# Step loop of the pooling stage: PSUM bank clearing, walk tables and readiness waits redistributed over the tensor, scalar and vector engines

A Trainium2 kernel in raw Bass, reviewed for correctness before it was run.

## The reference

~~~python
import numpy as np
import jax
import jax.numpy as jnp
def _softmax(x, axis=-1):
    return jax.nn.softmax(x, axis=axis)
def _gelu(x):
    return jax.nn.gelu(x, approximate=True)
def _silu(x):
    return jax.nn.silu(x)
def _sigmoid(x):
    return jax.nn.sigmoid(x)
def _layernorm(x, axis=-1, eps=1e-05):
    m = jnp.mean(x, axis=axis, keepdims=True)
    v = jnp.var(x, axis=axis, keepdims=True)
    return (x - m) / jnp.sqrt(v + eps)
def _scatter_add(tgt, idx, src, axis=0):
    return tgt.at[idx].add(src)
def _segment_sum(src, seg, n):
    return jax.ops.segment_sum(src, seg, n)
kernel_name = 'mk_gnn_preln_d1_gnn_r32_5e6e5a'
def setup_inputs(seed: int=0):
    np.random.seed(seed)
    _w = jnp.asarray
    def _rec_inputs():
        import jax
        import jax.numpy as jnp
        _gk = jax.random.key(seed)
        x = -0.0003713 + 1 * jax.random.normal(jax.random.fold_in(_gk, 1), (50000, 256), jnp.float32)
        src = jax.random.randint(jax.random.fold_in(_gk, 2), (25000,), 0, 50000, jnp.int32)
        dst = jnp.minimum((50000 * jax.random.uniform(jax.random.fold_in(_gk, 3), (25000,)) ** 2.0).astype(jnp.int32), 49999)
        _o = jnp.argsort(dst, stable=True)
        src = src[_o]
        dst = dst[_o]
        edge_attr_256 = -6.47781e-05 + 0.999943 * jax.random.normal(jax.random.fold_in(_gk, 12), (25000, 256), jnp.float32)
        return (x, src, dst, edge_attr_256)
    x, src, dst, edge_attr_256 = _rec_inputs()
    def _L0_gnn_setup():
        import jax, jax.numpy as jnp
        import numpy as np
        N_NODES = 50000
        N_EDGES = 25000
        DIM2 = 256
        N_TYPES = 256
        N_HEADS = 4
        TEMP = 1.0
        key = jax.random.key(seed)
        ks = jax.random.split(key, 8)
        src_embedding = jax.random.normal(ks[0], (N_NODES, DIM2), jnp.float32)
        edge_embedding = jax.random.normal(ks[1], (N_EDGES, DIM2), jnp.float32)
        src_idx = jax.random.randint(ks[2], (N_EDGES,), 0, N_NODES)
        dst_idx = jax.random.randint(ks[3], (N_EDGES,), 0, N_NODES)
        W_fc = jax.random.normal(ks[4], (N_TYPES, DIM2), jnp.float32) / np.sqrt(DIM2)
        b_fc = jnp.zeros((N_TYPES,), jnp.float32)
        Q = jax.random.normal(ks[5], (N_HEADS, N_TYPES), jnp.float32) / np.sqrt(N_TYPES)
        Wg = jax.random.normal(ks[6], (N_HEADS, N_TYPES), jnp.float32) / np.sqrt(N_TYPES)
        bg = jnp.zeros((N_HEADS,), jnp.float32)
        return {'src_embedding': src_embedding, 'edge_embedding': edge_embedding, 'W_fc': W_fc, 'b_fc': b_fc, 'Q': Q, 'Wg': Wg, 'bg': bg, 'src_idx': src_idx, 'dst_idx': dst_idx}
    _L0_gnn_all = _L0_gnn_setup()
    _L0_gnn_in = {k: v for k, v in _L0_gnn_all.items() if k in ('W_fc', 'b_fc', 'Q', 'Wg', 'bg')}
    del _L0_gnn_all
    return {'x': x, 'src': src, 'dst': dst, 'edge_attr_256': edge_attr_256, 'L0_gnn_W_fc': _L0_gnn_in['W_fc'], 'L0_gnn_b_fc': _L0_gnn_in['b_fc'], 'L0_gnn_Q': _L0_gnn_in['Q'], 'L0_gnn_Wg': _L0_gnn_in['Wg'], 'L0_gnn_bg': _L0_gnn_in['bg']}
def reference(x, src, dst, edge_attr_256, L0_gnn_W_fc, L0_gnn_b_fc, L0_gnn_Q, L0_gnn_Wg, L0_gnn_bg):
    import jax
    import jax.numpy as jnp
    def _L0_gnn_ref(src_embedding, edge_embedding, W_fc, b_fc, Q, Wg, bg, src_idx, dst_idx):
        import jax, jax.numpy as jnp
        import numpy as np
        N_NODES = 50000
        N_EDGES = 25000
        DIM2 = 256
        N_TYPES = 256
        N_HEADS = 4
        TEMP = 1.0
        msg = jax.nn.relu(src_embedding[src_idx] + edge_embedding)
        p = msg @ W_fc.T + b_fc
        scores = p @ Q.T / TEMP
        smax = jax.ops.segment_max(scores, dst_idx, num_segments=N_NODES)
        smax = jnp.where(jnp.isfinite(smax), smax, 0.0)
        w = jnp.exp(scores - smax[dst_idx])
        denom = jax.ops.segment_sum(w, dst_idx, num_segments=N_NODES)
        alpha = w / jnp.maximum(denom[dst_idx], 1e-09)
        pooled = jnp.stack([jax.ops.segment_sum(alpha[:, h:h + 1] * p, dst_idx, num_segments=N_NODES) for h in range(N_HEADS)], axis=1)
        deg = jax.ops.segment_sum(jnp.ones((p.shape[0],), p.dtype), dst_idx, num_segments=N_NODES)
        mean_p = jax.ops.segment_sum(p, dst_idx, num_segments=N_NODES) / jnp.maximum(deg, 1.0)[:, None]
        gate = jax.nn.softmax(mean_p @ Wg.T + bg, axis=-1)
        predict = jax.nn.sigmoid(jnp.einsum('nh,nht->nt', gate, pooled))
        return predict
    h = jnp.maximum(_layernorm(x, axis=-1), 0.0)
    x = x + _L0_gnn_ref(h, edge_attr_256, L0_gnn_W_fc, L0_gnn_b_fc, L0_gnn_Q, L0_gnn_Wg, L0_gnn_bg, src, dst)
    return x
_drawn_inputs = setup_inputs
def setup_inputs(seed=0):
    import zlib
    import numpy as np
    out = dict(_drawn_inputs(seed))
    spreads = {'L0_gnn_b_fc': (0.0, 0.737), 'L0_gnn_bg': (0.0, 0.8)}
    factors = {'L0_gnn_Q': 6.237, 'L0_gnn_Wg': 8.0}
    for name, (base, spread) in spreads.items():
        noise = np.random.default_rng([zlib.crc32(name.encode()), seed]).standard_normal(out[name].shape)
        drawn = base * np.exp(spread * noise) if base else spread * noise
        out[name] = jnp.asarray(drawn.astype(out[name].dtype))
    for name, factor in factors.items():
        out[name] = (out[name] * factor).astype(out[name].dtype)
    return out
~~~

## The kernel before

This version passed the check below.

Parts that the change does not touch are left out, as marked.

~~~python
from contextlib import ExitStack
import concourse.bass as bass
from concourse import mybir
F32 = mybir.dt.float32
I32 = mybir.dt.int32
ALU = mybir.AluOpType
ACT = mybir.ActivationFunctionType
AX = mybir.AxisListType
P = 128
BIG = 1.0e30
LN_EPS = 1e-5
BODY = 16
LEAD = 6
LAG = 4
UNROLL = 8
def gnn_layer(nc, x, src, dst, edge_attr, w_fc, b_fc, q_w, g_w, b_g, out):
    N, D = x.shape
    E = src.shape[0]
    T = w_fc.shape[0]
    H = q_w.shape[0]
    K = 2 * H
    C = 2 * H + 1
    KD, KT = D // P, T // P
    TILES = -(-E // P)
    LAST = E - (TILES - 1) * P
    BLK = -(-TILES // P)
    TP = BLK * P
    NODES = -(-N // P)
    STEPS = TILES + NODES
    PAD = 1 << 16
    SHIFT = P.bit_length() - 1
    NT = T + K
    assert BLK == 2 and KD == 2 and KT == 2 and N < PAD and H == 4
    BODIES = TILES // BODY
    SPLIT = 8
    RING = SPLIT * BODY - LAG
    STAGE = 8
    SPILL = TILES - RING
    assert RING % 4 == 0 and SPILL % 4 == 0 and SPILL <= RING and (RING + LAG) % BODY == 0
    GROUP = 4
    GROUPS = -(-NODES // GROUP)
    FULL = N // (GROUP * P)
    assert GROUPS == FULL + 1 and FULL % 2 == 1
    LAST_WHOLE = (N - FULL * GROUP * P) // P
    LOOPED = (FULL - 3) // 4 * 4
    XS, YS = 4, 4
    assert FULL % 4 == 1 and LAST_WHOLE == 2 and N % P and LOOPED + 3 < FULL
    scratch = nc.dram_tensor("p_spill", [SPILL * P, T], F32).ap()
    with ExitStack() as ctx:
        def sb(name, shape, dt=F32):
            return ctx.enter_context(nc.sbuf_tensor(name, shape, dt))
        def sem(name):
            return ctx.enter_context(nc.semaphore(name))
        bank = ctx.enter_context(nc.psum_tensor("bank", [P, 8, 512], F32))
        p_keep = sb("p_keep", [P, RING + STAGE, T])
        arena = sb("arena", [P, 10240])
        logits = sb("logits", [P, TP, K])
        w_all = sb("w_all", [P, KD, NT])
        bias = sb("bias", [P, NT])
        ident = sb("ident", [P, P])
        ones = sb("ones", [P, P])
        zeros = sb("zeros", [1, P], mybir.dt.bfloat16)
        step_f = sb("step_f", [P, STEPS])
        sel = sb("sel", [P, BLK, STEPS])
        rel = sb("rel", [P, STEPS])
        wgt = sb("wgt", [P, STEPS])
        dst_f = sb("dst_f", [P, BLK, P])
        idx = sb("idx", [P, TP], I32)
        idx_slot = sb("idx_slot", [P, BODY], I32)
        spread = sb("spread", [P, 4, P])
        stats = sb("stats", [P, BODY, 6])
        mv = sb("mv", [P, BODY, 2])
        rstd = sb("rstd", [P, BODY])
        negmr = sb("negmr", [P, BODY])
        eps = sb("eps", [P, 1])
        bg_b = sb("bg_b", [P, H])
        tile_f = sb("tile_f", [P, BLK])
        tile_i = sb("tile_i", [P, BLK], I32)
        s_done = sb("s_done", [P, BLK])
        node_of = sb("node_of", [P, BLK])
        node_i = sb("node_i", [P, BLK], I32)
        walk = sb("walk", [1, STEPS + 1], I32)
        node_end = sb("node_end", [1, NODES + 1], I32)
        tile_end = sb("tile_end", [1, TP], I32)
        o = 0
        xg = arena[:, o:o + BODY * D].rearrange("p (t d) -> p t d", d=D); o += BODY * D
        ea = arena[:, o:o + BODY * D].rearrange("p (t d) -> p t d", d=D); o += BODY * D
        u = arena[:, o:o + 4 * D].rearrange("p (t d) -> p t d", d=D); o += 4 * D
        msg_t = arena[:, o:o + 4 * D].rearrange("p (t c e) -> p t c e", c=KD, e=P); o += 4 * D
        assert o <= 10240
        o = 0
        RW = BLK * P
        val = arena[:, o:o + C * RW].rearrange("p (k e) -> p k e", k=C); o += C * RW
        run = arena[:, o:o + C * RW].rearrange("p (k e) -> p k e", k=C); o += C * RW
        tot = arena[:, o:o + C * RW].rearrange("p (k e) -> p k e", k=C); o += C * RW
        flag = arena[:, o:o + 6 * RW].rearrange("p (k e) -> p k e", k=6); o += 6 * RW
        row_b = arena[0:C, o:o + 6 * (TP + 1)].rearrange("p (k t) -> p k t", k=6); o += 6 * (TP + 1)
        carry = arena[:, o:o + BLK * 2 * C].rearrange("p (b s k) -> p b s k", b=BLK, s=2); o += BLK * 2 * C
        assert o <= 10240
        row_a = logits[0:C, :, :].rearrange("p t k -> p (t k)")[:, 0:7 * (TP + 1)].rearrange("p (k t) -> p k t", k=7)
        ends = tot[:, 0, 0:BLK * 2 * C].rearrange("p (b s k) -> p b s k", b=BLK, s=2)
        xin = arena[:, 0:XS * GROUP * D].rearrange("p (s q d) -> p s q d", s=XS, q=GROUP)
# ... lines 103 to 127 left out
        tables_ready = sem("tables_ready")
        dve_step, pool_step = sem("dve_step"), sem("pool_step")
        idx_copied, idx_seen, stats_seen = sem("idx_copied"), sem("idx_seen"), sem("stats_seen")
        gathered = [sem(f"gathered{k}") for k in range(BODY)]
        ea_in = [sem(f"ea_in{k}") for k in range(4)]
        stats_done, mv_done = sem("stats_done"), sem("mv_done")
        std_done, rstd_done, norm_ready = sem("std_done"), sem("rstd_done"), sem("norm_ready")
        ln_done, added, turned, relu_done = sem("ln_done"), sem("added"), sem("turned"), sem("relu_done")
        multiplied, p_out, padded = sem("multiplied"), sem("p_out"), sem("padded")
        spilled = [sem("spilled0"), sem("spilled1")]
        rows_turned, ends_turned, carries_ready = sem("rows_turned"), sem("ends_turned"), sem("carries_ready")
        totals_ready, carries_turned = sem("totals_ready"), sem("carries_turned")
        diff_ready, exp_done = sem("diff_ready"), sem("exp_done")
        c_ready, wgt_summed, wgt_ready = sem("c_ready"), sem("wgt_summed"), sem("wgt_ready")
        spread_ready, stepped = sem("spread_ready"), sem("stepped")
        p_ready, reloaded = sem("p_ready"), sem("reloaded")
        sig_done, summed = sem("sig_done"), sem("summed")
        x_in = [sem(f"x_in{k}") for k in range(XS)]
        stored = [sem(f"stored{k}") for k in range(YS)]
        t0_late = [False]
        def stage1(eng, tick):
            for k in range(-LEAD, BODY):
                tick(0, k, True)
            for a, b in ((1, SPLIT), (SPLIT, BODIES - 1)):
                t0_late[0] = a == SPLIT
                with eng.Fori(a, b) as body:
                    t0 = body * BODY
                    for k in range(BODY):
                        tick(t0, k, False)
            for k in range((BODIES - 1) * BODY, TILES + LAG):
                tick(0, k, True)
        block = ctx.enter_context(nc.Block())
        @block.sync
        def _(sp):
            sp.wait_ge(pads_set, 2)
            for half in range(2):
                sp.sem_inc(spilled[half], 16)
            for dram, tile, done_ in ((src, src_i, src_in), (dst, dst_i, dst_in)):
                whole = (TILES - 1) * P
                sp.dma_start(tile[:, 0, :], dram[0:P * P].rearrange("(t e) -> t e", e=P)).then_inc(done_, 16)
                sp.dma_start(tile[0:TILES - 1 - P, 1, :],
                             dram[P * P:whole].rearrange("(t e) -> t e", e=P)).then_inc(done_, 16)
# ... lines 170 to 174 left out
            with nc.allow_non_contiguous_dma(reason="one column of biases, once"):
                sp.dma_start(b_col, b_fc.rearrange("(c p) -> p c", p=P)).then_inc(w_in, 16)
            sp.dma_start(bias[:, 0:T], b_fc.rearrange("(a n) -> a n", a=1).broadcast_to([P, T])).then_inc(w_in, 16)
            sp.dma_start(bg_b[:, :], b_g.rearrange("(a n) -> a n", a=1).broadcast_to([P, H])).then_inc(w_in, 16)
            ea_rows = edge_attr[0:(TILES - 1) * P, :].rearrange("(t p) d -> p t d", p=P)
            def load_ea(t0, quad, first=False):
                if not first:
                    sp.wait_ge(added, t0 + 4 * quad - BODY + 4)
                sp.dma_start(ea[:, 4 * (quad % 4):4 * (quad % 4) + 4, :],
                             ea_rows[:, bass.ds(t0 + 4 * quad, 4), :]).then_inc(ea_in[quad % 4], 16)
            for quad in range(4):
                load_ea(0, quad, True)
            with sp.Fori(1, SPLIT) as body:
                t0 = body * BODY
                for quad in range(4):
                    load_ea(t0, quad)
            def spill(n4, half):
                sp.wait_ge(p_out, RING + n4 + 4)
                sp.dma_start(scratch[bass.ds(n4 * P, 4 * P), :].rearrange("(t p) d -> p t d", p=P),
                             p_keep[:, RING + 4 * half:RING + 4 * half + 4, :]).then_inc(spilled[half], 16)
            with sp.Fori(SPLIT, BODIES) as body:
                t0 = body * BODY
# ... lines 197 to 212 left out
            with sp.Fori(0, SPILL, 1) as n:
                end = sp.value_load(tile_end[0:1, bass.ds(n, 1)], min_val=1, max_val=STEPS)
                sp.wait_ge(stepped, end)
                sp.dma_start(p_keep[:, bass.ds(n, 1), :].rearrange("p t d -> p (t d)"),
                             scratch[bass.ds(n * P, P), :]).then_inc(reloaded, 16)
                sp.wait_ge(reloaded, 16 * n + 16)
                sp.sem_inc(p_ready, 1)
        @block.gpsimd
        def _(pool):
            pool.memset(src_i, 0).then_inc(pads_set, 1)
            pool.memset(dst_i, PAD).then_inc(pads_set, 1)
            pool.memset(ident[:, :], 0.0).then_inc(pool_step, 1)
            pool.wait_ge(pool_step, 1)
            pool.affine_select(out=ident[:, :], in_=ident[:, :], compare_op=ALU.not_equal, fill=1.0, base=0,
                               pattern=[[-1, P]], channel_multiplier=1).then_inc(const_set, 1)
            pool.memset(ones[:, :], 1.0).then_inc(const_set, 1)
            pool.memset(zeros[:, :], 0.0).then_inc(const_set, 1)
            pool.iota(step_i, pattern=[[1, STEPS]], base=0, channel_multiplier=0).then_inc(const_set, 1)
            pool.iota(tile_i[:, :], pattern=[[P, BLK]], base=0, channel_multiplier=1).then_inc(const_set, 1)
            pool.memset(eps[:, :], LN_EPS).then_inc(const_set, 1)
            pool.memset(logits[:, TILES - 1:TP, :], 0.0).then_inc(const_set, 1)
            pool.wait_ge(idx_ready, 1)
            def gather(t0, k, n=P, first=False):
                if not first:
                    pool.wait_ge(ln_done, t0 + k - BODY + 1)
                pool.tensor_copy(idx_slot[:, k:k + 1], idx[:, bass.ds(t0 + k, 1)]).then_inc(idx_copied, 1)
                pool.wait_ge(idx_copied, t0 + k + 1)
                pool.sem_inc(idx_seen, 1)
                pool.indirect_dma_start(out=xg[0:n, k, :], out_offset=None, in_=x,
                                        in_offset=bass.IndirectOffsetOnAxis(ap=idx_slot[0:n, k:k + 1], axis=0),
                                        ).then_inc(gathered[k], 16)
            for k in range(BODY):
                gather(0, k, first=True)
            with pool.Fori(1, BODIES) as body:
                t0 = body * BODY
                for k in range(BODY):
                    gather(t0, k)
            for k in range(TILES - BODIES * BODY):
                gather(BODIES * BODY, k, LAST if BODIES * BODY + k == TILES - 1 else P)
            with pool.Fori(0, FULL // 4) as four:
                g0 = four * 4
                for slot in range(4):
                    pool.wait_ge(sig_done, 2 + g0 + slot + 1)
                    pool.wait_ge(x_in[slot], g0 * 4 + 16)
                    pool.tensor_tensor(yout[:, slot, :, :], yout[:, slot, :, :], xin[:, slot, :, :],
                                       ALU.add).then_inc(summed, 1)
            for g in range(FULL - FULL % 4, GROUPS):
                slot = g % 4
                pool.wait_ge(sig_done, 2 + g + (2 if g == FULL else 1))
                pool.wait_ge(x_in[slot], 16 * (g // 4) + 16 + (16 if g == FULL else 0))
                whole = GROUP if g < FULL else (N - g * GROUP * P) // P
                ins = pool.tensor_tensor(yout[:, slot, 0:whole, :], yout[:, slot, 0:whole, :],
                                         xin[:, slot, 0:whole, :], ALU.add)
                if g == FULL:
                    left = N % P
                    ins.then_inc(pool_step, 1)
                    pool.wait_ge(pool_step, 2)
                    ins = pool.tensor_tensor(yout[0:left, slot, whole, :], yout[0:left, slot, whole, :],
                                             xin[0:left, slot, whole, :], ALU.add)
                ins.then_inc(summed, 1)
        @block.scalar
        def _(act):
            def tick(t0, k, edge):
                t = t0 + k
                m = k % BODY
                if not edge or 0 <= t < TILES:
                    act.wait_ge(norm_ready, (t0 // 4) + k // 4 + 1)
                    if not edge or t >= 4:
                        act.wait_ge(turned, t - 4 + 1)
                    n = LAST if edge and t == TILES - 1 else P
                    nc.scalar.activation(u[0:n, k % 4, :], xg[0:n, m, :], ACT.Relu, bias=negmr[0:n, m:m + 1],
                                         scale=rstd[0:n, m:m + 1]).then_inc(ln_done, 1)
                if not edge or 1 <= t <= TILES:
                    b = (k - 1) % 2
                    n = LAST if edge and t == TILES else P
                    act.wait_ge(turned, t)
                    if not edge or t >= 5:
                        act.wait_ge(multiplied, t - 4)
                    nc.scalar.activation(msg_t[:, (k - 1) % 4, :, 0:n],
                                         bank[:, b, 0:D].rearrange("p (c e) -> p c e", c=KD)[:, :, 0:n],
                                         ACT.Relu).then_inc(relu_done, 1)
                if k % 4 == (3 - LEAD + 1) % 4:
                    q = t + LEAD - 4
                    if not edge or 0 <= q < TILES:
                        m4 = (k + LEAD - 4) % BODY
                        n = P
                        act.wait_ge(mv_done, q + 4)
                        nc.scalar.activation(rstd[:, m4:m4 + 4], mv[:, m4:m4 + 4, 1], ACT.Sqrt,
                                             bias=eps[:, 0:1]).then_inc(std_done, 1)
            act.wait_ge(const_set, 7)
            stage1(act, tick)
            act.wait_ge(diff_ready, 1)
            nc.scalar.activation(val[:, 0:H, :], val[:, 0:H, :], ACT.Exp).then_inc(exp_done, 1)
            act.wait_ge(diff_ready, 2)
            nc.scalar.activation(run[:, H:K, :], run[:, H:K, :], ACT.Exp).then_inc(exp_done, 1)
            act.wait_ge(tables_ready, 1)
            act.wait_ge(wgt_ready, 1)
            act.sem_inc(sig_done, 2)
            x_rows = x[0:FULL * GROUP * P, :].rearrange("(t p) d -> p t d", p=P)
            o_rows = out[0:FULL * GROUP * P, :].rearrange("(t p) d -> p t d", p=P)
            last_row = (FULL * GROUP + LAST_WHOLE) * P
            def load_x(g, slot):
                act.dma_start(xin[:, slot, :, :], x_rows[:, bass.ds(g * GROUP, GROUP), :]).then_inc(x_in[slot], 16)
            def load_last_x():
                slot = FULL % XS
                act.dma_start(xin[:, slot, 0:LAST_WHOLE, :],
                              x[FULL * GROUP * P:last_row, :].rearrange("(t p) d -> p t d", p=P)
                              ).then_inc(x_in[slot], 16)
                act.dma_start(xin[0:N % P, slot, LAST_WHOLE, :], x[last_row:N, :]).then_inc(x_in[slot], 16)
            def sigmoid(g, slot):
                end = act.value_load(node_end[0:1, bass.ds(g * GROUP + GROUP - 1, 1)], min_val=1, max_val=STEPS)
                act.wait_ge(stepped, end)
                b = GROUP * (slot % 2)
                nc.scalar.activation(yout[:, slot, :, :], bank[:, b:b + GROUP, 0:T], ACT.Sigmoid).then_inc(sig_done, 1)
            def store(g, slot):
                act.wait_ge(summed, g + 1)
                act.dma_start(o_rows[:, bass.ds(g * GROUP, GROUP), :], yout[:, slot, :, :]).then_inc(stored[slot], 16)
            for g in range(3):
                load_x(g, g)
            for g in range(4):
                sigmoid(g, g)
                if g:
                    store(g - 1, g - 1)
                load_x(g + 3, (g + 3) % 4)
            with act.Fori(1, LOOPED // 4) as four:
                g0 = four * 4
                for slot in range(4):
                    act.wait_ge(stored[slot], 4 * g0)
                    sigmoid(g0 + slot, slot)
                    store(g0 + slot - 1, (slot - 1) % 4)
                    load_x(g0 + slot + 3, (slot + 3) % 4)
            for g in range(LOOPED, FULL):
                slot = g % 4
                act.wait_ge(stored[slot], 16 * (g // 4))
                sigmoid(g, slot)
                store(g - 1, (g - 1) % 4)
# ... lines 349 to 352 left out
            slot = FULL % 4
            act.wait_ge(stored[slot], 16 * (FULL // 4))
            act.wait_ge(stepped, STEPS)
            b = GROUP * (slot % 2)
            nc.scalar.activation(yout[:, slot, 0:LAST_WHOLE, :], bank[:, b:b + LAST_WHOLE, 0:T],
                                 ACT.Sigmoid).then_inc(sig_done, 1)
            nc.scalar.activation(yout[0:N % P, slot, LAST_WHOLE, :], bank[0:N % P, b + LAST_WHOLE, 0:T],
                                 ACT.Sigmoid).then_inc(sig_done, 1)
            store(FULL - 1, (FULL - 1) % 4)
            act.wait_ge(summed, GROUPS)
            act.dma_start(out[FULL * GROUP * P:last_row, :].rearrange("(t p) d -> p t d", p=P),
                          yout[:, slot, 0:LAST_WHOLE, :]).then_inc(stored[slot], 16)
            act.dma_start(out[last_row:N, :], yout[0:N % P, slot, LAST_WHOLE, :]).then_inc(stored[slot], 16)
            for k in range(YS):
                act.wait_ge(stored[k], 16 * len(range(k, GROUPS, YS)) + (16 if k == slot else 0))
        @block.tensor
        def _(pe):
            pe.wait_ge(const_set, 7)
            pe.wait_ge(src_f32, 1)
            for b in range(BLK):
                last = nc.tensor.transpose(bank[:, 6, b * P:(b + 1) * P], src_f[:, b, :], ident[:, :])
            last.then_inc(src_turned, 1)
            pe.wait_ge(w_in, 96)
            for c in range(KD):
                for t in range(KT):
# ... lines 378 to 383 left out
            last.then_inc(qg_turned, 1)
            pe.wait_ge(q_t_ready, 1)
            pe.wait_ge(b_ready, 1)
            for c in range(KD + 1):
                for t in range(KT):
# ... lines 389 to 391 left out
            last.then_inc(wq_done, 1)
            def by_step(lhs, rhs, b0, s_sem, m=P, cols=STEPS):
                for n0 in range(0, cols, 512):
                    n1 = min(cols, n0 + 512)
# ... lines 396 to 398 left out
                last.then_inc(s_sem, 1)
            pe.wait_ge(done_ready, 1)
            by_step(lambda b: ones[:, :], lambda b, n0, n1: done[:, b, n0:n1], 0, i_summed)
            pe.wait_ge(sel_ready, 1)
            by_step(lambda b: dst_f[:, b, :], lambda b, n0, n1: sel[:, b, n0:n1], 2, rel_summed)
            pe.wait_ge(ended_ready, 1)
            by_step(lambda b: ones[:, :], lambda b, n0, n1: done[:, b, n0:n1], 0, end_summed, cols=NODES)
            for b in range(BLK):
                last = nc.tensor.transpose(bank[0:1, 6, b * P:(b + 1) * P], s_done[:, b:b + 1], ident[:, :])
            last.then_inc(end_summed, 1)
            pe.wait_ge(tables_ready, 1)
            def tick(t0, k, edge):
                t = t0 + k
                if not edge or 0 <= t < TILES:
                    n = LAST if edge and t == TILES - 1 else P
                    pe.wait_ge(added, t + 1)
                    if not edge or t >= 2:
                        pe.wait_ge(relu_done, t - 1)
                    for c in range(KD):
                        last = nc.tensor.transpose(bank[:, k % 2, c * P:c * P + n], u[0:n, k % 4, c * P:(c + 1) * P],
                                                   ident[0:n, 0:n])
                    last.then_inc(turned, 1)
                if not edge or 1 <= t <= TILES:
                    n = LAST if edge and t == TILES else P
                    pe.wait_ge(relu_done, t)
                    if not edge or t >= 5:
                        pe.wait_ge(p_out, t - 4)
                    for c in range(KD):
                        last = nc.tensor.matmul(bank[0:n, 2 + (k - 1) % 4, 0:NT], msg_t[:, (k - 1) % 4, c, 0:n],
                                                w_all[:, c, :], start=(c == 0), stop=(c == KD - 1))
                    last.then_inc(multiplied, 1)
            stage1(pe, tick)
            pe.wait_ge(p_out, TILES)
            for k in range(K):
                for b in range(BLK):
                    last = nc.tensor.transpose(bank[:, k // 2, (k % 2) * TP + b * P:(k % 2) * TP + (b + 1) * P],
                                               logits[:, b * P:(b + 1) * P, k], ident[:, :])
            last.then_inc(rows_turned, 1)
            def turn_ends(cols, m, count):
                pe.wait_ge(totals_ready, count)
                for side in range(2):
                    for b in range(BLK):
                        last = nc.tensor.transpose(bank[0:m, 5, side * TP + b * P:side * TP + (b + 1) * P],
                                                   cols(b, side), ident[:, :])
                last.then_inc(ends_turned, 1)
            def turn_carries(m, count):
                pe.wait_ge(carries_ready, count)
                for b in range(BLK):
                    for side in range(2):
                        o = (2 * b + side) * C
                        last = nc.tensor.transpose(bank[:, 4, o:o + m], row_b[0:m, 3 + side, b * P:(b + 1) * P],
                                                   ident[0:m, 0:m])
                last.then_inc(carries_turned, 1)
            edge_of = lambda b, side: b * P + (P - 1) * side
            turn_ends(lambda b, side: ends[:, b, side, :], C, 1)
            turn_ends(lambda b, side: tot[:, 0:H, edge_of(b, side)], H, 2)
            turn_carries(H, 1)
            turn_ends(lambda b, side: tot[:, 0:C, edge_of(b, side)], C, 3)
            turn_carries(C, 2)
            pe.wait_ge(c_ready, 1)
            by_step(lambda b: flag[:, 2, b * P:(b + 1) * P], lambda b, n0, n1: sel[:, b, n0:n1], 6, wgt_summed)
            def step(s, s_slot, code):
                j, slot, late = code >> 8, (code >> 1) & 127, code & 1
                pe.wait_ge(sig_done, ((j + 1) >> 2) + 1)
                nc.tensor.matmul(bank[:, bass.ds((j + 1) & 7, 1), 510:512], zeros[0:1, 0:P], zeros[0:1, 0:2],
                                 start=True, stop=True, skip_group_check=True)
                pe.wait_ge(spread_ready, s + 1)
                pe.wait_ge(p_ready, slot + late * RING + 1)
                nc.tensor.matmul(bank[:, bass.ds(j & 7, 1), 0:T], spread[:, s_slot, :],
                                 p_keep[:, bass.ds(slot, 1), :], start=False, stop=True,
                                 skip_group_check=True).then_inc(stepped, 1)
            def codes(s, n):
                return nc.values_load_multi_w_load_instructions(
                    walk[0:1, bass.ds(s, n)], engines=[pe.engine], min_val=0, max_val=NODES * 256 - 1)[1]
            pe.wait_ge(wgt_ready, 1)
            nc.tensor.matmul(bank[:, 0, 510:512], zeros[0:1, 0:P], zeros[0:1, 0:2], start=True, stop=True,
                             skip_group_check=True)
            with pe.Fori(0, STEPS // UNROLL) as n:
                s0 = n * UNROLL
                for k, code in enumerate(codes(s0, UNROLL)):
                    step(s0 + k, k % 4, code)
            s0 = STEPS - STEPS % UNROLL
            for k, code in enumerate(codes(s0, STEPS % UNROLL)):
                step(s0 + k, k % 4, code)
        @block.vector
        def _(dve):
            steps = [0]
            def then(ins):
                steps[0] += 1
                ins.then_inc(dve_step, 1)
                dve.wait_ge(dve_step, steps[0])
            v = nc.vector
            dve.wait_ge(const_set, 7)
            dve.wait_ge(src_in, 48)
            v.tensor_copy(src_f, src_i).then_inc(src_f32, 1)
            v.tensor_copy(step_f[:, :], step_i)
            v.tensor_copy(tile_f[:, :], tile_i[:, :])
            dve.wait_ge(dst_in, 48)
            then(v.tensor_copy(dst_f[:, :, :], dst_i))
            dve.wait_ge(src_turned, 1)
            v.tensor_copy(idx[:, :], bank[:, 6, 0:TP]).then_inc(idx_ready, 1)
            dve.wait_ge(w_in, 96)
            v.tensor_copy(b_rep, b_col.unsqueeze(2).broadcast_to([P, KT, P])).then_inc(b_ready, 1)
            dve.wait_ge(w_turned, 1)
            v.tensor_copy(w_all[:, :, 0:T], bank[:, 7, :].rearrange("p (c t) -> p c t", c=KD))
# ... lines 504 to 517 left out
            dve.wait_ge(i_summed, 1)
            v.tensor_copy(i_of[:, 0:512], bank[:, 0, :])
            then(v.tensor_copy(i_of[:, 512:STEPS], bank[:, 1, 0:STEPS - 512]))
            for b in range(BLK):
                ins = v.tensor_scalar(sel[:, b, :], i_of, tile_f[:, b:b + 1], None, ALU.is_equal)
            ins.then_inc(sel_ready, 1)
            for b in range(BLK):
                ins = v.tensor_scalar(done[:, b, 0:NODES], step_f[:, 0:NODES], node_of[:, b:b + 1], None, ALU.is_ge)
            ins.then_inc(ended_ready, 1)
            then(v.scalar_tensor_tensor(j_of[:, 0:STEPS], i_of, -1.0, step_f[:, :], ALU.mult, ALU.add))
            dve.wait_ge(rel_summed, 1)
            v.scalar_tensor_tensor(rel[:, 0:512], j_of[:, 0:512], -float(P), bank[:, 2, :], ALU.mult, ALU.add)
            then(v.scalar_tensor_tensor(rel[:, 512:STEPS], j_of[:, 512:STEPS], -float(P),
                                        bank[:, 3, 0:STEPS - 512], ALU.mult, ALU.add))
            r0, r1 = done[0:1, 0, 0:STEPS], done[0:1, 1, 0:STEPS]
            dve.wait_ge(end_summed, 2)
            first = rel_tmp[0:1, :]
            then(v.tensor_scalar(r0, i_of[0:1, :], float(TILES - 1), None, ALU.min))
            then(v.tensor_scalar(r1, r0, float(RING), None, ALU.is_ge))
            then(v.scalar_tensor_tensor(r0, r1, -float(RING), r0, ALU.mult, ALU.add))
            then(v.scalar_tensor_tensor(r0, j_of[0:1, 0:STEPS], 128.0, r0, ALU.mult, ALU.add))
            then(v.scalar_tensor_tensor(r0, r0, 2.0, r1, ALU.mult, ALU.add))
            v.tensor_copy(walk[0:1, 0:STEPS], r0)
            then(v.scalar_tensor_tensor(first[:, 0:NODES], bank[0:1, 0, 0:NODES], 1.0, step_f[0:1, 0:NODES],
                                        ALU.add, ALU.add))
            v.tensor_scalar(node_end[0:1, 0:NODES], first[:, 0:NODES], float(STEPS), None, ALU.min)
            then(v.tensor_scalar(tile_end[0:1, :], bank[0:1, 6, 0:TP], 1.0, float(STEPS), ALU.add, ALU.min))
            dve.sem_inc(tables_ready, 1)
            def tick(t0, k, edge):
                t = t0 + k
                n, m = t + LEAD, (k + LEAD) % BODY
                ahead = not edge or 0 <= n < TILES
                na = LAST if edge and n == TILES - 1 else P
                if ahead:
                    dve.wait_ge(gathered[m], (t0 if not edge else 0) + 16 * ((k + LEAD) // BODY) + 16)
                    v.bn_stats(stats[0:na, m, :], xg[0:na, m, :]).then_inc(stats_done, 1)
                if not edge or 0 <= t < TILES:
                    r = LAST if edge and t == TILES - 1 else P
                    q = (k // 4) % 4
                    dve.wait_ge(ln_done, t + 1)
                    more = 16 if edge and t >= BODIES * BODY else 0
                    dve.wait_ge(ea_in[q], (t0 if not edge else 0) + 16 * (k // BODY) + 16 + more)
                    v.tensor_tensor(u[0:r, k % 4, :], u[0:r, k % 4, :], ea[0:r, k % BODY, :],
                                    ALU.add).then_inc(added, 1)
                if not edge or LAG <= t < TILES + LAG:
                    e = t - LAG
# ... lines 564 to 566 left out
                    if late:
                        slot = RING + (k - LAG - RING) % STAGE
                        if not edge or e >= RING + STAGE:
                            w = (2 * t0 - 2 * SPLIT * BODY + 16 * (k // 8)) if not edge else 16 * ((e - RING) // 8)
                            w = w + 16
                            dve.wait_ge(spilled[(slot - RING) // 4], w)
                        to = p_keep[:, slot:slot + 1, :].rearrange("p t d -> p (t d)")
                        if r < P:
# ... lines 575 to 579 left out
                    v.tensor_tensor(logits[0:r, bass.ds(e, 1), :].rearrange("p t k -> p (t k)"), bank[0:r, b, T:NT],
                                    bias[0:r, T:NT], ALU.add)
                    v.tensor_tensor(to[0:r], bank[0:r, b, 0:T], bias[0:r, 0:T], ALU.add).then_inc(p_out, 1)
                if k % 4 == (3 - LEAD) % 4 and ahead:
                    dve.wait_ge(stats_done, n + 1)
# ... lines 585 to 588 left out
                if k % 4 == 3:
                    q = t + LEAD - 5
                    if not edge or 0 <= q < TILES:
# ... lines 592 to 596 left out
                        v.scalar_tensor_tensor(negmr[:, m4:m4 + 4], mv[:, m4:m4 + 4, 0], -1.0, rstd[:, m4:m4 + 4],
                                               ALU.mult, ALU.mult).then_inc(norm_ready, 1)
            stage1(dve, tick)
            same, same_next, end, in_first, in_last, neg = (flag[:, n, :] for n in range(6))
# ... lines 601 to 637 left out
            then(v.tensor_scalar(cneg, cont, 1.0, BIG, ALU.subtract, ALU.mult))
            def over_edges(k, ops, data0):
                for n in range(k):
                    ins = v.tensor_tensor_scan(run[:, n, :], data0, val[:, n, :], 0.0, *ops)
# ... lines 642 to 648 left out
                dve.sem_inc(totals_ready, 1)
            def over_tiles(k, ops, is_max, count):
                dve.wait_ge(ends_turned, count + 1)
                v.tensor_copy(first_v[0:k, 0:TP], bank[0:k, 5, 0:TP])
# ... lines 653 to 708 left out
            then(v.tensor_tensor(run[:, 0:2, :], run[:, H:H + 2, :], run[:, H + 2:K, :], ALU.add))
            then(v.tensor_tensor(run[:, 0, :], run[:, 0, :], run[:, 1, :], ALU.add))
            then(v.reciprocal(run[:, 0, :], run[:, 0, :]))
            then(v.tensor_tensor(tot[:, 0:2, :], tot[:, 0:2, :], tot[:, 2:4, :], ALU.add))
            then(v.tensor_tensor(tot[:, 0, :], tot[:, 0, :], tot[:, 1, :], ALU.add))
            then(v.tensor_tensor(flag[:, 2, :], tot[:, 0, :], run[:, 0, :], ALU.mult))
            dve.sem_inc(c_ready, 1)
            dve.wait_ge(wgt_summed, 1)
            v.tensor_copy(wgt[:, 0:512], bank[:, 6, :])
            then(v.tensor_copy(wgt[:, 512:STEPS], bank[:, 7, 0:STEPS - 512]))
            dve.sem_inc(wgt_ready, 1)
            def spread_out(s, slot, wait):
                if wait:
                    dve.wait_ge(stepped, s - 3)
                v.tensor_scalar(spread[:, slot, :], step_f[:, 0:P], rel[:, bass.ds(s, 1)], wgt[:, bass.ds(s, 1)],
                                ALU.is_equal, ALU.mult).then_inc(spread_ready, 1)
            for s in range(UNROLL):
                spread_out(s, s % 4, s >= 4)
            with dve.Fori(1, STEPS // UNROLL) as n:
                s0 = n * UNROLL
                for k in range(UNROLL):
                    spread_out(s0 + k, k % 4, True)
            for s in range(STEPS - STEPS % UNROLL, STEPS):
                spread_out(s, s % 4, True)
_INS = ['x', 'src', 'dst', 'edge_attr_256', 'L0_gnn_W_fc', 'L0_gnn_b_fc', 'L0_gnn_Q', 'L0_gnn_Wg', 'L0_gnn_bg']
_OUTS = [((50000, 256), 'float32')]
def kernel(**inputs):
    import numpy as _np
    import concourse.bacc as _bacc
    from concourse import mybir as _mybir
    from concourse.bass_utils import run_bass_kernel_spmd as _run
    nc = _bacc.Bacc("TRN2", target_bir_lowering=False, num_devices=1)
    arrays, args = {}, []
    for name in _INS:
        a = _np.ascontiguousarray(inputs[name])
        arrays[f"in_{name}_dram"] = a
        args.append(nc.dram_tensor(f"in_{name}_dram", a.shape, _mybir.dt.from_np(a.dtype), kind="ExternalInput").ap())
    for i, (shape, dtype) in enumerate(_OUTS):
        dt = _mybir.dt.from_np(_np.dtype(dtype))
        args.append(nc.dram_tensor(f"out_{i}_dram", shape, dt, kind="ExternalOutput").ap())
# ... lines 749 to 752 left out
~~~

## The change

The change lightens the tensor engine's loop over the 587 (edge tile, node block) steps. All eight banks are zeroed once by matmuls, and ScalarE writes zeros back after each group's sigmoid but the last, so every step is a single accumulating matmul. VectorE precomputes ready-made PSUM and `p_keep` element offsets (`walk_bank`, `walk_p`), replacing the packed code the tensor engine had to decode. The waits on `p_ready` and on a free bank move to VectorE, once per four steps through `need_p` and `need_bank`, and reach the tensor engine through `spread_ready`.

~~~diff
--- before.py
+++ after.py
@@ -29,8 +29,9 @@
     STEPS = TILES + NODES
     PAD = 1 << 16
     SHIFT = P.bit_length() - 1
     NT = T + K
+    FOURS = STEPS // 4
     assert BLK == 2 and KD == 2 and KT == 2 and N < PAD and H == 4
     BODIES = TILES // BODY
     SPLIT = 8
     RING = SPLIT * BODY - LAG
@@ -58,9 +59,9 @@
         w_all = sb("w_all", [P, KD, NT])
         bias = sb("bias", [P, NT])
         ident = sb("ident", [P, P])
         ones = sb("ones", [P, P])
-        zeros = sb("zeros", [1, P], mybir.dt.bfloat16)
+        zeros = sb("zeros", [P, T], mybir.dt.bfloat16)
         step_f = sb("step_f", [P, STEPS])
         sel = sb("sel", [P, BLK, STEPS])
         rel = sb("rel", [P, STEPS])
         wgt = sb("wgt", [P, STEPS])
@@ -78,11 +79,12 @@
         tile_i = sb("tile_i", [P, BLK], I32)
         s_done = sb("s_done", [P, BLK])
         node_of = sb("node_of", [P, BLK])
         node_i = sb("node_i", [P, BLK], I32)
-        walk = sb("walk", [1, STEPS + 1], I32)
-        node_end = sb("node_end", [1, NODES + 1], I32)
-        tile_end = sb("tile_end", [1, TP], I32)
+        by_s = sb("by_s", [P, STEPS], I32)
+        walk_bank, walk_p = by_s[0:1, :], by_s[32:33, :]
+        by_n = sb("by_n", [P, NODES + 1], I32)
+        tile_end, need_p, need_bank, node_end = (by_n[32 * n:32 * n + 1, :] for n in range(4))
         o = 0
         xg = arena[:, o:o + BODY * D].rearrange("p (t d) -> p t d", d=D); o += BODY * D
         ea = arena[:, o:o + BODY * D].rearrange("p (t d) -> p t d", d=D); o += BODY * D
         u = arena[:, o:o + 4 * D].rearrange("p (t d) -> p t d", d=D); o += 4 * D
@@ -140,9 +142,9 @@
         diff_ready, exp_done = sem("diff_ready"), sem("exp_done")
         c_ready, wgt_summed, wgt_ready = sem("c_ready"), sem("wgt_summed"), sem("wgt_ready")
         spread_ready, stepped = sem("spread_ready"), sem("stepped")
         p_ready, reloaded = sem("p_ready"), sem("reloaded")
-        sig_done, summed = sem("sig_done"), sem("summed")
+        sig_done, bank_zero, summed = sem("sig_done"), sem("bank_zero"), sem("summed")
         x_in = [sem(f"x_in{k}") for k in range(XS)]
         stored = [sem(f"stored{k}") for k in range(YS)]
         t0_late = [False]
         def stage1(eng, tick):
@@ -251,15 +253,15 @@
                 gather(BODIES * BODY, k, LAST if BODIES * BODY + k == TILES - 1 else P)
             with pool.Fori(0, FULL // 4) as four:
                 g0 = four * 4
                 for slot in range(4):
-                    pool.wait_ge(sig_done, 2 + g0 + slot + 1)
+                    pool.wait_ge(sig_done, g0 + slot + 1)
                     pool.wait_ge(x_in[slot], g0 * 4 + 16)
                     pool.tensor_tensor(yout[:, slot, :, :], yout[:, slot, :, :], xin[:, slot, :, :],
                                        ALU.add).then_inc(summed, 1)
             for g in range(FULL - FULL % 4, GROUPS):
                 slot = g % 4
-                pool.wait_ge(sig_done, 2 + g + (2 if g == FULL else 1))
+                pool.wait_ge(sig_done, g + (2 if g == FULL else 1))
                 pool.wait_ge(x_in[slot], 16 * (g // 4) + 16 + (16 if g == FULL else 0))
                 whole = GROUP if g < FULL else (N - g * GROUP * P) // P
                 ins = pool.tensor_tensor(yout[:, slot, 0:whole, :], yout[:, slot, 0:whole, :],
                                          xin[:, slot, 0:whole, :], ALU.add)
@@ -306,9 +308,9 @@
             act.wait_ge(diff_ready, 2)
             nc.scalar.activation(run[:, H:K, :], run[:, H:K, :], ACT.Exp).then_inc(exp_done, 1)
             act.wait_ge(tables_ready, 1)
             act.wait_ge(wgt_ready, 1)
-            act.sem_inc(sig_done, 2)
+            act.sem_inc(bank_zero, 2)
             x_rows = x[0:FULL * GROUP * P, :].rearrange("(t p) d -> p t d", p=P)
             o_rows = out[0:FULL * GROUP * P, :].rearrange("(t p) d -> p t d", p=P)
             last_row = (FULL * GROUP + LAST_WHOLE) * P
             def load_x(g, slot):
@@ -323,8 +325,10 @@
                 end = act.value_load(node_end[0:1, bass.ds(g * GROUP + GROUP - 1, 1)], min_val=1, max_val=STEPS)
                 act.wait_ge(stepped, end)
                 b = GROUP * (slot % 2)
                 nc.scalar.activation(yout[:, slot, :, :], bank[:, b:b + GROUP, 0:T], ACT.Sigmoid).then_inc(sig_done, 1)
+                nc.scalar.activation(bank[:, b:b + GROUP, 0:T], zeros[:, :].unsqueeze(1).broadcast_to([P, GROUP, T]),
+                                     ACT.Copy).then_inc(bank_zero, 1)
             def store(g, slot):
                 act.wait_ge(summed, g + 1)
                 act.dma_start(o_rows[:, bass.ds(g * GROUP, GROUP), :], yout[:, slot, :, :]).then_inc(stored[slot], 16)
             for g in range(3):
@@ -456,31 +460,22 @@
             turn_ends(lambda b, side: tot[:, 0:C, edge_of(b, side)], C, 3)
             turn_carries(C, 2)
             pe.wait_ge(c_ready, 1)
             by_step(lambda b: flag[:, 2, b * P:(b + 1) * P], lambda b, n0, n1: sel[:, b, n0:n1], 6, wgt_summed)
-            def step(s, s_slot, code):
-                j, slot, late = code >> 8, (code >> 1) & 127, code & 1
-                pe.wait_ge(sig_done, ((j + 1) >> 2) + 1)
-                nc.tensor.matmul(bank[:, bass.ds((j + 1) & 7, 1), 510:512], zeros[0:1, 0:P], zeros[0:1, 0:2],
-                                 start=True, stop=True, skip_group_check=True)
-                pe.wait_ge(spread_ready, s + 1)
-                pe.wait_ge(p_ready, slot + late * RING + 1)
-                nc.tensor.matmul(bank[:, bass.ds(j & 7, 1), 0:T], spread[:, s_slot, :],
-                                 p_keep[:, bass.ds(slot, 1), :], start=False, stop=True,
-                                 skip_group_check=True).then_inc(stepped, 1)
-            def codes(s, n):
-                return nc.values_load_multi_w_load_instructions(
-                    walk[0:1, bass.ds(s, n)], engines=[pe.engine], min_val=0, max_val=NODES * 256 - 1)[1]
+            banks, kept = bank[:, :, :].rearrange("p b n -> p (b n)"), p_keep[:, :, :].rearrange("p t d -> p (t d)")
+            def steps(s0, n):
+                load = lambda table, top: nc.values_load_multi_w_load_instructions(
+                    table[:, bass.ds(s0, n)], engines=[pe.engine], min_val=0, max_val=top)[1]
+                for k, (o, r) in enumerate(zip(load(walk_bank, 7 * 512), load(walk_p, (RING - 1) * T))):
+                    pe.wait_ge(spread_ready, s0 + k + 1)
+                    nc.tensor.matmul(banks[:, bass.ds(o, T)], spread[:, k % 4, :], kept[:, bass.ds(r, T)],
+                                     start=False, stop=True, skip_group_check=True).then_inc(stepped, 1)
             pe.wait_ge(wgt_ready, 1)
-            nc.tensor.matmul(bank[:, 0, 510:512], zeros[0:1, 0:P], zeros[0:1, 0:2], start=True, stop=True,
-                             skip_group_check=True)
+            for b in range(8):
+                nc.tensor.matmul(bank[:, b, 0:T], zeros[:, 0:P], zeros[:, 0:T], start=True, stop=True)
             with pe.Fori(0, STEPS // UNROLL) as n:
-                s0 = n * UNROLL
-                for k, code in enumerate(codes(s0, UNROLL)):
-                    step(s0 + k, k % 4, code)
-            s0 = STEPS - STEPS % UNROLL
-            for k, code in enumerate(codes(s0, STEPS % UNROLL)):
-                step(s0 + k, k % 4, code)
+                steps(n * UNROLL, UNROLL)
+            steps(STEPS - STEPS % UNROLL, STEPS % UNROLL)
         @block.vector
         def _(dve):
             steps = [0]
             def then(ins):
@@ -528,21 +523,24 @@
             dve.wait_ge(rel_summed, 1)
             v.scalar_tensor_tensor(rel[:, 0:512], j_of[:, 0:512], -float(P), bank[:, 2, :], ALU.mult, ALU.add)
             then(v.scalar_tensor_tensor(rel[:, 512:STEPS], j_of[:, 512:STEPS], -float(P),
                                         bank[:, 3, 0:STEPS - 512], ALU.mult, ALU.add))
-            r0, r1 = done[0:1, 0, 0:STEPS], done[0:1, 1, 0:STEPS]
             dve.wait_ge(end_summed, 2)
-            first = rel_tmp[0:1, :]
-            then(v.tensor_scalar(r0, i_of[0:1, :], float(TILES - 1), None, ALU.min))
-            then(v.tensor_scalar(r1, r0, float(RING), None, ALU.is_ge))
-            then(v.scalar_tensor_tensor(r0, r1, -float(RING), r0, ALU.mult, ALU.add))
-            then(v.scalar_tensor_tensor(r0, j_of[0:1, 0:STEPS], 128.0, r0, ALU.mult, ALU.add))
-            then(v.scalar_tensor_tensor(r0, r0, 2.0, r1, ALU.mult, ALU.add))
-            v.tensor_copy(walk[0:1, 0:STEPS], r0)
-            then(v.scalar_tensor_tensor(first[:, 0:NODES], bank[0:1, 0, 0:NODES], 1.0, step_f[0:1, 0:NODES],
+            tile, slot, j_int = done[:, 0, 0:STEPS], done[:, 1, 0:STEPS], rel_tmp.bitcast(I32)
+            then(v.tensor_copy(j_int, j_of[:, 0:STEPS]))
+            v.tensor_scalar(walk_bank, j_int[0:1, :], 7, 9, ALU.bitwise_and, ALU.logical_shift_left)
+            then(v.tensor_scalar(j_int[64:65, :], j_int[64:65, :], 2, None, ALU.logical_shift_right))
+            v.tensor_scalar(need_bank[:, 0:FOURS], j_int[64:65, 3:4 * FOURS:4], 1.0, None, ALU.add)
+            then(v.tensor_scalar(tile, i_of, float(TILES - 1), None, ALU.min))
+            v.tensor_scalar(need_p[:, 0:FOURS], tile[32:33, 3:4 * FOURS:4], 1.0, None, ALU.add)
+            then(v.tensor_scalar(slot, tile, float(RING), -float(RING), ALU.is_ge, ALU.mult))
+            then(v.tensor_tensor(slot, slot, tile, ALU.add))
+            v.tensor_scalar(walk_p, slot[32:33, :], float(T), None, ALU.mult)
+            node = rel_tmp[96:97, 0:NODES]
+            then(v.scalar_tensor_tensor(node, bank[96:97, 0, 0:NODES], 1.0, step_f[96:97, 0:NODES],
                                         ALU.add, ALU.add))
-            v.tensor_scalar(node_end[0:1, 0:NODES], first[:, 0:NODES], float(STEPS), None, ALU.min)
-            then(v.tensor_scalar(tile_end[0:1, :], bank[0:1, 6, 0:TP], 1.0, float(STEPS), ALU.add, ALU.min))
+            v.tensor_scalar(node_end[:, 0:NODES], node, float(STEPS), None, ALU.min)
+            then(v.tensor_scalar(tile_end[:, 0:TP], bank[0:1, 6, 0:TP], 1.0, float(STEPS), ALU.add, ALU.min))
             dve.sem_inc(tables_ready, 1)
             def tick(t0, k, edge):
                 t = t0 + k
                 n, m = t + LEAD, (k + LEAD) % BODY
@@ -721,15 +719,20 @@
                 if wait:
                     dve.wait_ge(stepped, s - 3)
                 v.tensor_scalar(spread[:, slot, :], step_f[:, 0:P], rel[:, bass.ds(s, 1)], wgt[:, bass.ds(s, 1)],
                                 ALU.is_equal, ALU.mult).then_inc(spread_ready, 1)
-            for s in range(UNROLL):
-                spread_out(s, s % 4, s >= 4)
-            with dve.Fori(1, STEPS // UNROLL) as n:
-                s0 = n * UNROLL
-                for k in range(UNROLL):
-                    spread_out(s0 + k, k % 4, True)
-            for s in range(STEPS - STEPS % UNROLL, STEPS):
+            for s in range(4):
+                spread_out(s, s, False)
+            with dve.Fori(1, FOURS) as n:
+                tiles = dve.value_load(need_p[:, bass.ds(n, 1)], min_val=1, max_val=TILES)
+                groups = dve.value_load(need_bank[:, bass.ds(n, 1)], min_val=1, max_val=GROUPS)
+                dve.wait_ge(p_ready, tiles)
+                dve.wait_ge(bank_zero, groups)
+                for k in range(4):
+                    spread_out(4 * n + k, k, True)
+            dve.wait_ge(p_ready, TILES)
+            dve.wait_ge(bank_zero, GROUPS)
+            for s in range(4 * FOURS, STEPS):
                 spread_out(s, s % 4, True)
 _INS = ['x', 'src', 'dst', 'edge_attr_256', 'L0_gnn_W_fc', 'L0_gnn_b_fc', 'L0_gnn_Q', 'L0_gnn_Wg', 'L0_gnn_bg']
 _OUTS = [((50000, 256), 'float32')]
 def kernel(**inputs):
~~~

## The check

The check is the build for the chip, then a run in the instruction-level simulator with its race detector on. The run must end, and the outputs must be finite and agree with the reference within bounds. The ways it can end:

A. it passes
B. a data race: two accesses to the same memory (SBUF, PSUM or DRAM) that nothing orders, a PSUM bank conflict among them
C. a semaphore race: a wait that different increments can meet, or an increment or clear that is not ordered with a wait and can change what the wait sees
D. deadlock or hang: instructions wait on each other for ever, whether the build finds the cycle, the simulator stops, or the run times out
E. NaN or inf turns up in an output or on the way
F. wrong values: finite, but they differ from the reference by more than the check allows
G. a read of memory that was never written or still holds another tile's data, or an access out of bounds
H. the build refuses the kernel: no space, an operand or instruction that the hardware rules do not allow, or a check of the builder such as low-precision accumulation
I. the chip stops the program with an error

## The review, before the run

Sizes: TILES 196, NODES 391, STEPS 587, RING 124, SPILL 72, FULL 97, GROUPS 98, FOURS 146.

**PSUM banks.** The eight zero matmuls (`start=True`, columns 0:T) run after `pe.wait_ge(wgt_ready, 1)`. By then DVE has copied banks 6 and 7 and everything earlier. They overwrite any NaN and set the written bits on columns 0:256. The Trainium skill's PSUM page says ScalarE writes leave those bits alone, so later `start=False` matmuls add onto the zeros from `ACT.Copy`. If the bits were clear, the first matmul would overwrite, with the same result.

**Bank reuse.** Group g uses the half that group g-2 used, so it needs `bank_zero` ≥ 2+(g-2)+1 = g+1. `need_bank` is (j>>2)+1 at step 4n+3, the largest j of the four, so it matches. ACT's Copy precedes `bank_zero`, DVE waits on it before spreading, and PE waits on `spread_ready`, so the order is transitive. The first four steps have j ≤ 3 and need only the initial zeroing. The total is 2+97 = 99 against a final wait of 98.

**Deadlock over batching.** If step 4n+3 is in group g, step 4n has j ≥ 4g-3. Block 4g-5, the last of group g-2, therefore ended before step 4n. Its `node_end` is at most 4n, which PE reaches with spreads already issued. For the tail, j at step 584 is at least 389, so `node_end[383]` ≤ 584 and group 95 can finish.

**p_ready.** The old wait was tile+1. `need_p` is tile+1 at step 4n+3, and tile never decreases. A reload of tile 124+m needs tile m finished, more than a hundred steps earlier. The last wait, 196, was already the old maximum. The initial grant lies in hidden SP lines that did not change. The first four steps read slots 0 to 3, ordered by `pe.wait_ge(p_out, TILES)`.

**sig_done.** The initial 2 is gone from both sides. Pool waits for g+1, then 99 at the end, against 97+2 increments. PE no longer waits on it.

**Spread slots.** `stepped ≥ s-3` still guards reuse. PE's `k % 4` agrees because 8n and 584 are multiples of four. `spread_ready` totals 587.

**Tables.** `3:4*FOURS:4` gives 146 entries ending at 583. `(j & 7) << 9` is at most 3584, and adding 256 stays within 4096. Slots are at most 123, so `walk_p` ≤ 31488. Each row's inputs and output share a start partition (0, 32, 64 or 96). `i_of`, `j_of`, `step_f` and the ones-matmul in bank 0 hold equal values on all partitions, so rows 32, 64 and 96 are valid. Every same-engine read after write has a `then` between; the bare writes are covered by the last `then` before `tables_ready`. `node` overwrites only partition 96 of `rel_tmp`, whose integer copy nobody reads there.

**Done buffer.** `tile` and `slot` now overwrite all partitions of `done`, after `dve.wait_ge(end_summed, 2)`, so PE has finished reading it.

**zeros.** It is memset whole by Pool; PE and ACT both wait for `const_set` 7. SBUF use falls slightly.

**Numerics.** Adding onto exact zero equals the old overwrite. Empty nodes still get sigmoid(0).

**Least trust.** In `sigmoid`, the Copy writes the banks that the preceding Sigmoid reads, with no semaphore between. This is a write after read on one in-order engine; the Trainium skill's PSUM page calls ScalarE's queue strict FIFO. The measured same-engine hazard in the VectorE page is a read after a write, so this order should hold, but a stricter detector could object.

Next come builder questions: `rel_tmp` must be exactly STEPS wide for the copy from `j_of[:, 0:STEPS]`, and its definition is hidden. PE now holds sixteen loaded registers per trip. `banks[:, bass.ds(o, T)]` cannot be shown statically to stay in one bank, although every real offset is a multiple of 512. Register loads now come from partitions 32, 64 and 96.

Chances: A 79%, B 7%, C 1%, D 2%, E 1%, F 3%, G 1%, H 5%, I 1%.

Forecast: A.

## The result

The version failed with a data race.

~~~text
RaceCondition: Single-core race (core 0)
WRITE(bank) without proper synchronization with prior op READ(bank) which is Activation instruction #447, but this WRITE is only synchronized with Activation instructions through #443.
Prior Instruction I-1260 : ACT Activation wait:S[stepped]>=R[Activation_tmp_load_by_n_1250] out=[dt.float32@arena_set+4096:[[10240, 128], [1, 1024]]] in=[dt.float32@bank_set:[[4096, 128], [512, 4], [1, 256]], 0, 1, 0] func=ActivationFunctionType.Sigmoid  update:S[sig_done]++1
Current Instruction I-1261 : ACT Activation out=[dt.float32@bank_set:[[4096, 128], [512, 4], [1, 256]]] in=[dt.bfloat16@zeros_set:[[256, 128], [0, 4], [1, 256]], 0, 1, 0] func=ActivationFunctionType.Copy  update:S[bank_zero]++1
~~~

## The repair

A later version passed the same check. Against the failing version:

~~~diff
--- before.py
+++ after.py
@@ -320,18 +320,19 @@
                 act.dma_start(xin[:, slot, 0:LAST_WHOLE, :],
                               x[FULL * GROUP * P:last_row, :].rearrange("(t p) d -> p t d", p=P)
                               ).then_inc(x_in[slot], 16)
                 act.dma_start(xin[0:N % P, slot, LAST_WHOLE, :], x[last_row:N, :]).then_inc(x_in[slot], 16)
             def sigmoid(g, slot):
                 end = act.value_load(node_end[0:1, bass.ds(g * GROUP + GROUP - 1, 1)], min_val=1, max_val=STEPS)
                 act.wait_ge(stepped, end)
                 b = GROUP * (slot % 2)
                 nc.scalar.activation(yout[:, slot, :, :], bank[:, b:b + GROUP, 0:T], ACT.Sigmoid).then_inc(sig_done, 1)
+                act.wait_ge(sig_done, g + 1)
                 nc.scalar.activation(bank[:, b:b + GROUP, 0:T], zeros[:, :].unsqueeze(1).broadcast_to([P, GROUP, T]),
                                      ACT.Copy).then_inc(bank_zero, 1)
             def store(g, slot):
                 act.wait_ge(summed, g + 1)
                 act.dma_start(o_rows[:, bass.ds(g * GROUP, GROUP), :], yout[:, slot, :, :]).then_inc(stored[slot], 16)
             for g in range(3):
                 load_x(g, g)
             for g in range(4):
                 sigmoid(g, g)
~~~

## Why

The fault is in `sigmoid(g, slot)` in the scalar block. It issues two activations on one engine over the same PSUM range, `bank[:, b:b + GROUP, 0:T]`. The first reads it: `nc.scalar.activation(yout[:, slot, :, :], bank[:, b:b + GROUP, 0:T], ACT.Sigmoid).then_inc(sig_done, 1)`. The added second one writes it with `ACT.Copy` from `zeros` and increments `bank_zero`. Nothing stands between them.

The detector did not take program order on ScalarE as proof that the earlier read was complete. It wanted the write ordered behind the reader's completion, which a semaphore raised by the reader and waited for before the write provides. The tool text shows the gap. The Sigmoid carries `wait:S[stepped]>=R[Activation_tmp_load_by_n_1250]` and `update:S[sig_done]++1`. The Copy carries only `update:S[bank_zero]++1` and no wait. The address pattern `[[4096, 128], [512, 4], [1, 256]]` is the same in both.

The numbers fit the first call, g = 0. Stage 1 issues 196 normalising Relus, 196 message Relus and 49 Sqrts on ScalarE, 441 in all. The two Exps make 443. ScalarE then passes `act.wait_ge(wgt_ready, 1)`, which DVE raises after the softmax weights are done, so everything through the second Exp is known complete. That agrees with "only synchronized with Activation instructions through #443".

Three `load_x` starts would be 444 to 446 and the Sigmoid 447, if the tool counts DMA starts but not waits, `sem_inc` or `value_load`. The bank pattern has no offset, so b = 0. The output at `arena_set+4096` lies just past `xin`, which takes 4 * 4 * 256 = 4096 elements; that suits slot 0. The counting rule itself is not printed. The fault does not depend on it, because every call of `sigmoid` issues the same unfenced pair.

Before the change no such pair existed. Only PE overwrote the banks after the Sigmoid, and it did so behind `pe.wait_ge(sig_done, ((j + 1) >> 2) + 1)`. The change made ScalarE the cleaner of the banks and dropped that wait. The completion of the Sigmoid read then no longer gated the next write to its banks, the Copy.

The repair is one line between the two activations: `act.wait_ge(sig_done, g + 1)`. `sig_done` starts at zero, since the initial `act.sem_inc(sig_done, 2)` became `act.sem_inc(bank_zero, 2)`. Each call adds exactly one, so the value reaches g + 1 only when the Sigmoid of group g is complete. The same formula serves the unrolled calls and the `Fori`, where g is `g0 + slot`.

This cures the race and does not merely hide it. The increment is attached to the reading instruction, so the Copy now starts after a real completion. `bank_zero` implies that the Sigmoid has finished, so DVE's `dve.wait_ge(bank_zero, groups)` and, through `spread_ready`, PE's next matmuls are ordered behind that read. The diff has no other changed line.

The later version passed the whole check, so the new tables, the partition-32 rows, the `need_p` and `need_bank` waits and the eight zero matmuls were not a fault under this check. The evidence does not show what the extra wait costs in time.

## On a chip

Harm on a chip is not shown. The ScalarE page of the Trainium skill says back-to-back activations overlap by about 93 ns, so the Copy can start before the Sigmoid is complete, but the same-engine hazards measured in the VectorE page are reads after writes, not a write after a read. Both activations walk the range in the same order through a queue described as strict FIFO, so corruption looks unlikely; that is an inference from the code and those pages.

## The review in hindsight

The review named the exact place and then chose A with B at 7%. The step that went wrong, for this check, is the conclusion "so this order should hold", drawn from the strict FIFO queue. Strict FIFO speaks of the order in which instructions enter the engine. It does not say that the first is complete before the second begins to write, and the check had a race detector that follows completions.

The next clause, "but a stricter detector could object", was the forecast, and it was left as an aside. The kernel showed the rule. DVE's helper `then` increments `dve_step` and waits for it on the same engine. Pool puts `pool.wait_ge(pool_step, 1)` between its `memset` and `affine_select` on `ident`, and `pool.wait_ge(idx_copied, t0 + k + 1)` behind its own copy. The two on Pool guard reads after writes, not a write after a read; still, dependent instructions on one engine are fenced there, and the new pair was not.

The review applied this rule to DVE ("Every same-engine read after write has a `then` between") but on ScalarE it noted the missing semaphore and let the pair pass. A search of the printed code for any wait by ScalarE on `sig_done` would have found none. The closed points on bank reuse, `need_p`, `sig_done` totals and table rows held in the repaired run.

## What to carry to other kernels

When a change gives an engine a second instruction that overwrites what its previous instruction reads, look between the two for a wait that proves the reader complete, such as one on the reader's own completion semaphore, or for an explicit drain. Program order on one engine did not satisfy the detector here, even for a write after a read. When clean-up of a buffer moves to the engine that last read it, check that the old cross-engine wait on that read has been replaced, not just dropped.
